# A change to a kernel

A Trainium2 kernel in raw Bass. Each change is traced through the code before it is run; then its result is given, and at the end why.

## The inputs

From the reference program:

~~~python
kernel_name = 'mk_decoder_postln_d1_seqx_r4_1db7b8'
~~~

The reference program's inputs, by name, type and shape:

~~~text
x: float32 [8, 512, 256]
ctx_1024: float32 [8, 512, 256]
L0_attn_Wq: float32 [256, 256]
L0_attn_Wkv: float32 [256, 512]
L0_attn_q_g: float32 [16]
L0_attn_q_b: float32 [16]
L0_attn_k_g: float32 [16]
L0_attn_k_b: float32 [16]
L0_attn_Wwin: float32 [256, 32]
L0_attn_bwin: float32 [32]
L0_attn_Wout: float32 [256, 256]
L0_ffn_router_w: float32 [8, 256]
L0_ffn_expert_w1: float32 [8, 1024, 256]
L0_ffn_expert_w2: float32 [8, 256, 1024]
~~~

## The kernel

This version passes the check below. Parts that the changes do not touch are left out, as marked.

~~~python
from contextlib import ExitStack
import concourse.bass as bass
from concourse import mybir
F32 = mybir.dt.float32
I32 = mybir.dt.int32
U32 = mybir.dt.uint32
BF16 = mybir.dt.bfloat16
F16 = mybir.dt.float16
ALU = mybir.AluOpType
ACT = mybir.ActivationFunctionType
AX = mybir.AxisListType
P = 128
B, L, E = 8, 512, 256
T = B * L
C = E // P
H, D = 16, 16
K = 17
R = K // 2
CHUNK = T // P
ROWS = CHUNK + 2 * R
GROUPS = 4
GROUP = CHUNK // GROUPS
PER = L // CHUNK
PARTS = ((0, 8), (8, 16), (16, 24), (24, 30), (30, 32))
LAG = 14
QKVW = 3 * E + 2 * H
EPS = 1e-5
SCALE = D ** -0.5
PENALTY = 1e4
W0 = (K + 1) // 2
ORDER = tuple(range(CHUNK - GROUP, CHUNK)) + tuple(range(CHUNK - GROUP))
X_QUAD = 4
K_PIECE = 2
K_PIECES = GROUP // K_PIECE
QT = L // P
TILES = T // P
MASKED = 1e10
LOW = 10856
# ... lines 39 to 44 stand in the diff
TOP_BITS = 15
X_BITS = 11
SLOTS = TOP * T // P + N_EXP
EXP_BITS = N_EXP.bit_length() - 1
PART = TOP * T // P // 4
AT_IDENT = 0
AT_REACH = AT_IDENT + P
AT_MASK = AT_REACH + K
AT_BELOW = AT_MASK + P
AT_COUNT = AT_BELOW + P
AT_TILE = AT_COUNT + P
AT_ROW = AT_TILE + TOP * TILES
AT_SPILL = AT_ROW + 1
N_CONST = AT_SPILL + 1
def host_consts():
    import numpy as np
    i, j = np.arange(P)[:, None], np.arange(P)[None, :]
    wide = lambda a: np.broadcast_to(a, (P, len(a)))
    parts = [
        i == j,
        wide(np.abs(np.arange(K) - R)),
        np.where(j > i, -MASKED, 0.0),
        i < j,
        wide(np.arange(P)),
        wide(np.arange(TOP * TILES)),
        i + 1.0,
        T + i * 1.0,
    ]
    return np.ascontiguousarray(np.concatenate(parts, axis=1).astype(np.float32))
def steps(eng, n, body, peeled=2, start=0, unrolled=2):
    first = max(start, peeled)
    for t in range(start, first):
        body(t, t % 2, t // 2)
    if first < n:
        with eng.Fori(first // unrolled, n // unrolled) as i:
            for v in range(unrolled):
                body(unrolled * i + v, v % 2, unrolled // 2 * i + v // 2)
def quads(eng, n, body, peeled=4):
    for t in range(peeled):
        body(t, t % 4, t // 4)
    with eng.Fori(peeled // 4, n // 4) as i:
        for v in range(4):
            body(4 * i + v, v, i)
def order_of_group(g):
    return (g + 1) % GROUPS
def past(t, k):
    return not isinstance(t, int) or t >= k
def group(ap, g):
    return ap[:, g * GROUP:(g + 1) * GROUP]
def row(ap, t):
    return ap[:, bass.ds(t, 1)]
def decoder_layer(nc, x, x_steps, ctx, ctx_t, Wq, Wkv, q_g, q_b, k_g, k_b, Wwin, bwin, Wout,
                  router_t, w1_t, w2_t, shape_consts, out):
    stack = ExitStack()
    with stack:
# ... lines 100 to 107 left out
        arena = sb("arena", [P, LOW + (CHUNK + 2 * ROWS) * E])
# ... lines 109 to 155 left out
        assert low_used["cross"] <= LOW - EW // 2
# ... lines 157 to 180 left out
        gates_t = carve(low, LOW - EW // 2 - P, P)
        is_slot = next_low("route", TOP * TILES, SLOTS).bitcast(BF16)
        assert low_used["route"] <= LOW - EW // 2
# ... lines 184 to 187 left out
        w_f32 = carve(big, 0, N_EXP, 2, EW)
        arena16 = arena[:, :].bitcast(F16)
        w_low = arena16[:, 2 * LOW:2 * LOW + 4 * N_EXP * EW].rearrange("p (e k x) -> p e k x", k=2, x=2 * EW)
        w_high = arena16[:, 2 * LOW - EW:2 * LOW - EW + 4 * N_EXP * EW].rearrange("p (e k x) -> p e k x", k=2, x=2 * EW)
        w_parts = arena16[:, 2 * LOW - EW:2 * LOW - EW + 4 * N_EXP * EW].rearrange("p (e k x) -> p e k x", k=4, x=EW)
        scale_at = rest_at + 2 * TOP * TILES
        scale_bits = carve(mid, scale_at, 8).bitcast(I32)
        w_scale = carve(mid, scale_at, 8)
        w1_scale, w2_scale, up_scale, hid_scale, y_scale1, y_scale2 = (w_scale[:, k:k + 1] for k in range(6))
# ... lines 197 to 207 left out
        assert low_used["experts"] <= LOW - EW // 2
# ... lines 209 to 361 left out
        w_high_made = sem("w_high_made")
        w_low_made = sem("w_low_made")
# ... lines 364 to 404 left out
        def _(sp):
# ... lines 406 to 448 left out
            def load_x_res(t, u, i):
                if past(t, 1):
                    sp.wait_ge(w_squared, 2 * t)
                for k, w in enumerate((w1_t, w2_t)):
                    parts = w.rearrange("e r c -> (e r c)").rearrange("(n p x) -> n p x", p=P, x=PIECE)
                    sp.dma_start(w_piece[:, k, :], parts[bass.ds(t, 1)].rearrange("a p x -> p (a x)")).then_inc(w_piece_loaded, 16)
                if past(t, 2):
                    sp.wait_ge(res_kept, t - 1)
                sp.dma_start(x_res[:, u, :], x_chunk[:, bass.ds(t, 1), :].rearrange("p a e -> p (a e)")).then_inc(x_res_loaded[u], 16)
# ... lines 458 to 464 left out
            def load_sequence(b, u, i):
# ... lines 466 to 473 left out
                sp.dma_start(x1_n[:, u], x1_seq[bass.ds(b, 1)].rearrange(rows_of, p=P)).then_inc(x1_loaded[u], 16)
                sp.dma_start(ctx_ts[:, u], ctx_t[bass.ds(b, 1)].rearrange("a (c p) l -> p (a c) l", p=P)).then_inc(ctx_loaded[u], 16)
                sp.dma_start(ctx_sb[:, u], ctx[bass.ds(b, 1)].rearrange(rows_of, p=P)).then_inc(ctx_loaded[u], 16)
                for k, (w, x) in enumerate(((w1_t, F), (w2_t, E))):
                    sp.dma_start(w_f32[:, bass.ds(b, 1), k, :].rearrange("p a (r x) -> p (a r) x", x=x),
                                 w[bass.ds(b, 1)].rearrange("a (r p) x -> p (a r) x", p=P)).then_inc(w_loaded, 16)
                if past(b, 1):
                    store_x2(b - 1, 1 - u)
            def store_x2(b, u):
                sp.wait_ge(x2_ready, QT * (b + 1))
                sp.dma_start(x2_seq[bass.ds(b, 1)].rearrange("a (t p) e -> p (a t) e", p=P),
                             x2[:, bass.ds(QT * b, QT), :]).then_inc(x2_stored[u], 16)
# ... lines 486 to 505 left out
        def _(pe):
# ... lines 507 to 527 left out
            def mix(t, u, i, products=av_prod, ready=av_ready):
                if past(t, 2):
                    pe.wait_ge(mixed_copied, t - 1)
                for half, (a, n) in enumerate(((0, W0), (W0, K - W0))):
                    pe.wait_ge(ready, 2 * t + half + 1 if ready is av_ready else half + 1)
                    for w in range(n):
                        for c in range(C):
                            last = nc.tensor.matmul(psum[:, u, c * P:(c + 1) * P], products[half][:, w, c * P:(c + 1) * P],
# ... lines 536 to 588 left out
                            last = nc.tensor.matmul(psum[:, 6 + q % 2, 0:E], probs_t[:, q % 2, k, :], ctx_sb[:, u, k, :],
                                                    start=(k == 0), stop=(k == q))
                        last.then_inc(av_done, 1)
                        if more and q == QT - 2:
                            pe.wait_ge(x1_loaded[1 - u], 16 * (i + u) + 16)
                            transpose_x1(1 - u, 0)
                        if more and q == QT - 1:
                            transpose_x1(1 - u, 1)
            def transpose_x2(b, b_u):
                pe.wait_ge(normed2, QT * (b + 1))
                for c in range(C):
                    for t in range(QT):
                        last = nc.tensor.transpose(psum[:, 6 + c, t * P:(t + 1) * P],
                                                   x1_n[:, b_u, t, c * P:(c + 1) * P], ident)
                last.then_inc(x2t_done, 1)
            def route(b):
                pe.wait_ge(x2t_copied, b + 1)
                for t in range(QT):
                    for c in range(C):
                        last = nc.tensor.matmul(psum[:, 7, t * N_EXP:(t + 1) * N_EXP], x2_t[:, c, t * P:(t + 1) * P],
                                                router_w[:, c, :], start=(c == 0), stop=(c == C - 1))
                last.then_inc(router_done, 1)
            pe.wait_ge(w_exps, 1)
            pe.wait_ge(x1_loaded[0], 16)
            for c in range(C):
                transpose_x1(0, c)
            steps(pe, B - 2, attend)
            attend(B - 2, 0, B // 2 - 1)
            attend(B - 1, 1, B // 2 - 1, more=False)
            pe.wait_ge(sum2_done, T // P)
            transpose_x2(B - 1, 1)
            route(B - 1)
            pe.wait_ge(picked_made, 1)
            nc.tensor.matmul(psum[:, 0, 0:TILES * N_EXP], consts[:, AT_BELOW:AT_BELOW + P],
                             picked.rearrange("p t n -> p (t n)"), start=True, stop=True)
            nc.tensor.matmul(psum[:, 1, 0:TILES * N_EXP], ones_pp[:, :],
                             picked.rearrange("p t n -> p (t n)"), start=True, stop=True).then_inc(counted, 1)
            for j in range(TOP * TILES):
                if j % PART == 0:
                    pe.wait_ge(rows_marked, j // PART + 1)
                    pe.wait_ge(slots_marked, j // PART + 1)
                last = nc.tensor.matmul(psum[:, 2, 0:2 * SLOTS], is_row[:, j, :], is_slot[:, j, :],
                                        start=(j == 0), stop=(j == TOP * TILES - 1))
            last.then_inc(table_done, 1)
# ... lines 633 to 639 stand in the diff
                pe.wait_ge(rows_loaded[v], 16 * i + 16)
                for c in range(C):
                    last = nc.tensor.transpose(psum[:, v % 2, c * P:(c + 1) * P], rows[:, v, c * P:(c + 1) * P], ident)
                last.then_inc(rows_t_done, 1)
            def up(u, e, j):
                dst = psum[:, 2 + 2 * u + j // 4, j % 4 * P:(j % 4 + 1) * P]
                for k, (w, x) in enumerate(((w_high, rows_hi), (w_high, rows_lo), (w_low, rows_hi))):
                    for c in range(C):
                        last = nc.tensor.matmul(dst, block_of(w, e, 0, c * F + j * P, P), x[:, u, c * P:(c + 1) * P],
                                                start=(k == 0 and c == 0), stop=(k == 2 and c == C - 1))
                return last
            def down(u, e, j):
                both = w_parts[:, bass.ds(e, 1), 2:4, j * E:(j + 1) * E].rearrange("p a k n -> p (a k) n")
                high = w_parts[:, bass.ds(e, 1), 2:3, j * E:(j + 1) * E].rearrange("p a k n -> p (a k) n")
                nc.tensor.matmul(psum[:, 6 + u, :], hid_hi[:, u, j * P:(j + 1) * P], both, start=(j == 0), stop=False,
                                 skip_group_check=True)
                return nc.tensor.matmul(psum[:, 6 + u, E:2 * E], hid_lo[:, u, j * P:(j + 1) * P], high, start=False,
                                        stop=(j == FB - 1), skip_group_check=True)
            def products(s, u, e_up, e_down):
                if e_up is not None:
                    pe.wait_ge(rows_low, s)
                if e_down is not None:
                    pe.wait_ge(hid_low, s - 2)
                    if past(s, 5):
                        pe.wait_ge(y_copied, s - 4)
                for j in range(FB):
                    if e_up is not None:
                        last_up = up(1 - u, e_up, j)
                    if e_down is not None:
                        last_down = down(1 - u, e_down, j)
                if e_up is not None:
                    last_up.then_inc(up_done, 1)
                if e_down is not None:
                    last_down.then_inc(down_done, 1)
            def expert(word, at):
                pair, second = divmod(at, 2)
                return (word >> (EXP_BITS * (second - 2 * pair))) & (N_EXP - 1)
            def load_word(i):
                return pe.value_load(slot_word[0:1, bass.ds(i, 1)], min_val=0, max_val=N_EXP ** 8 - 1)
            def four_lots(i):
                word = load_word(2 * i + 1)
                for v in range(4):
                    s, u = 4 * i + v, v % 2
                    transpose_rows(s, v, i)
# ... lines 684 to 693 left out
        def _(act):
# ... lines 695 to 709 left out
            def half_of(k):
                return slice(k * CHUNK // 2, (k + 1) * CHUNK // 2)
# ... lines 712 to 765 left out
            def square_weights(t, u, i):
                act.wait_ge(w_piece_loaded, 32 * t + 32)
                for k in range(2):
                    nc.scalar.activation(w_piece[:, k, :], w_piece[:, k, :], ACT.Square,
                                         accum_out=w_squares[:, k, bass.ds(t, 1)]).then_inc(w_squared, 1)
            def keep(t, u):
                act.wait_ge(res_summed, t + 1)
                nc.scalar.activation(row(q_all, t), x_res[:, u:u + 1, :], ACT.Copy,
                                     accum_out=res_sum[:, bass.ds(t, 1)]).then_inc(res_kept, 1)
            def take_mean(t):
                act.wait_ge(res_kept, t + 1)
                nc.scalar.activation(neg_mean[:, bass.ds(t, 1)], res_sum[:, bass.ds(t, 1)], ACT.Copy,
                                     scale=-1.0 / E).then_inc(res_mean_made, 1)
            def take_spread(t):
                act.wait_ge(res_mean_made, t + 1)
                if past(t, 1):
                    act.wait_ge(res_squared, t)
                nc.scalar.activation(squares_beside, q_all[:, bass.ds(t, 1), :].rearrange("p a e -> p (a e)"), ACT.Square,
                                     bias=neg_mean[:, bass.ds(t, 1)],
                                     accum_out=res_spread[:, bass.ds(t, 1)]).then_inc(res_squared, 1)
            def norm1(t):
                if not isinstance(t, int) or t % GROUP == 0:
                    act.wait_ge(norm1_shift, t // GROUP + 1)
                nc.scalar.activation(row(q_all, t), row(q_all, t), ACT.Identity, bias=mean1[:, bass.ds(t, 1)],
                                     scale=rstd1[:, bass.ds(t, 1)]).then_inc(x1_ready, 1)
            act.wait_ge(silu_done, CHUNK)
            act.wait_ge(q_ready, 2 * order_of_group(0) + 2)
            for t in range(2):
                copy_queries(t, t)
            square(CHUNK - 1, 1)
            win_silus(1)
            gates(0)
            win_sigmoids(1)
            head_roots(GROUPS - 1)
            gates(1)
            steps(act, LAG, window, LAG)
            steps(act, CHUNK - 2, window, LAG, LAG)
            for t in range(CHUNK - 2, CHUNK):
                window(t, t % 2, t // 2, more=False)
            for t in range(CHUNK - LAG, PARTS[2][1]):
                norm1(t)
            keep(CHUNK - 3, 1)
            take_mean(CHUNK - 4)
            mixed_out(CHUNK - 2, 0)
            take_spread(CHUNK - 4)
            take_mean(CHUNK - 3)
            take_spread(CHUNK - 3)
            mixed_out(CHUNK - 1, 1)
            keep(CHUNK - 2, 0)
            take_mean(CHUNK - 2)
            take_spread(CHUNK - 2)
            keep(CHUNK - 1, 1)
            take_mean(CHUNK - 1)
            take_spread(CHUNK - 1)
            def copy_x1t(b):
                for c in range(C):
                    act.wait_ge(x1t_done, 2 * b + c + 1)
                    if past(b, 2):
                        act.wait_ge(router_done, b - 1)
# ... lines 825 to 831 stand in the diff
                        act.wait_ge(pt_done, QT * b + t - 1)
                    elif past(b, 1):
                        act.wait_ge(pt_done, QT * b + t - 1)
                    nc.scalar.activation(probs[:, t % 2, 0:(t + 1) * P], psum[:, t, 0:(t + 1) * P], ACT.Exp,
                                         bias=bias2[:, u, t:t + 1], scale=1.0 / E ** 0.5,
                                         accum_out=row_sum[:, u, t:t + 1]).then_inc(exp2_done, 1)
                def copy(t):
                    act.wait_ge(pt_done, QT * b + t + 1)
                    if t < 2 and past(b, 1):
                        act.wait_ge(router_done, b)
                    if t >= 2:
                        act.wait_ge(av_done, QT * b + t - 1)
                    elif past(b, 1):
                        act.wait_ge(av_done, QT * b + t - 1)
                    nc.scalar.activation(probs_t[:, t % 2, 0:t + 1, :], psum[:, 4 + t % 2, 0:(t + 1) * P].rearrange(
                        "p (k n) -> p k n", n=P), ACT.Copy).then_inc(pt_copied, 1)
                if past(b, 1):
                    keep_x2(b - 1, 1 - u)
                    x2_transposed(b - 1)
# ... lines 851 to 872 stand in the diff
            def x2_transposed(b):
                act.wait_ge(x2t_done, b + 1)
                nc.scalar.activation(x2_t[:, :, :], psum[:, 6:8, :], ACT.Copy).then_inc(x2t_copied, 1)
            act.wait_ge(x1_last, CHUNK - PARTS[3][0])
            copy_x1t(0)
# ... lines 878 to 888 stand in the diff
            def lot(s, v, i):
                u = v % 2
                act.wait_ge(rows_t_done, s + 1)
                nc.scalar.activation(rows_hi[:, u, :], psum[:, u, 0:E], ACT.Copy, scale=2.0 ** X_BITS).then_inc(rows_high, 1)
                if past(s, 3):
                    result_beside(s - 3, (v + 1) % 4, i if v == 3 else i - 1)
                if past(s, 1):
                    gelu(s - 1, 1 - u)
            def result_beside(s, v, i):
                u = v % 2
                act.wait_ge(down_done, s + 1)
                act.wait_ge(gate_loaded[v], 16 * i + 16)
                if past(s, 2):
                    act.wait_ge(y_copied, s - 1)
                nc.scalar.activation(y_side[:, u, :], psum[:, 6 + u, E:2 * E], ACT.Identity,
                                     scale=gate_col[:, v, :]).then_inc(y_beside, 1)
            def gelu(s, u):
                act.wait_ge(up_done, s + 1)
                if past(s, 2):
                    act.wait_ge(hid_low, s - 1)
                nc.scalar.activation(hid[:, u, :].rearrange("p (h f) -> p h f", h=2), psum[:, 2 + 2 * u:4 + 2 * u, :], ACT.Gelu,
                                     scale=up_scale).then_inc(gelu_done, 1)
            for i in range(TOP * TILES // PART):
                act.wait_ge(slot_tiles, i + 1)
                nc.scalar.activation(is_slot[:, i * PART:(i + 1) * PART, SLOTS:], is_slot[:, i * PART:(i + 1) * PART, SLOTS:],
                                     ACT.Copy, scale=consts[:, AT_ROW:AT_ROW + 1]).then_inc(slots_marked, 1)
            act.wait_ge(gates_turned, 1)
            nc.scalar.activation(gates_t[0:TOP * TILES, :], psum[0:TOP * TILES, 3, 0:P], ACT.Copy).then_inc(gates_copied, 1)
            act.wait_ge(routed, 1)
            quads(act, SLOTS, lot, 8)
            result_beside(SLOTS - 3, 1, SLOTS // 4 - 1)
            gelu(SLOTS - 1, 1)
            result_beside(SLOTS - 2, 2, SLOTS // 4 - 1)
            result_beside(SLOTS - 1, 3, SLOTS // 4 - 1)
            def norm3(g, u, v):
                if g >= 2:
                    act.wait_ge(out_stored[u], 16 * (g // 2))
                act.wait_ge(shift3_made, g + 1)
                for t in range(QT):
                    nc.scalar.activation(out_rows[:, u, t, :], sum3[:, v, t, :], ACT.Identity, bias=mean3[:, v, t:t + 1],
                                         scale=rstd3[:, v, t:t + 1]).then_inc(out_ready, 1)
                act.wait_ge(out_ready, QT * (g + 1))
                act.dma_start(out_group[g].rearrange("(p t) e -> p t e", p=P),
                              out_rows[:, u]).then_inc(out_stored[u], 16)
# ... lines 933 to 935 left out
        def _(pool):
# ... lines 937 to 951 left out
            def queries_of(j, half):
                n = j * GROUP + half * GROUP // 2
                return q_all[:, ORDER[n]:ORDER[n] + GROUP // 2, :]
            def scale_queries(j, half):
                pool.wait_ge(gained, GROUP * (j + 1))
                pool.wait_ge(rstd_heads, j + 1)
                part = queries_of(j, half).rearrange("p s (h d) -> p s h d", d=D)
                rstd = query_rstd[:, j % 2, half * GROUP // 2:(half + 1) * GROUP // 2, :]
                nc.gpsimd.tensor_tensor(part, part, rstd.unsqueeze(3).to_broadcast([P, GROUP // 2, H, D]),
                                        ALU.mult).then_inc(q_scaled, 1)
            def shift_queries(j, half):
                pool.wait_ge(q_scaled, 2 * j + half + 1)
                part = queries_of(j, half).rearrange("p s (h d) -> p (s h) d", d=D)
                nc.gpsimd.tensor_tensor(part, part, biases[:, 0:1, :].to_broadcast([P, GROUP // 2 * H, D]),
# ... lines 966 to 976 left out
            def weigh_values(t, u):
# ... lines 978 to 981 left out
                for half, (a, n) in enumerate(((0, W0), (W0, K - W0))):
                    if past(t, 1):
                        pool.wait_ge(av_used, 2 * t + half - 1)
                    values = v_all[:, bass.ds(t + a, n), :].rearrange("p w (h d) -> p w h d", d=D)
                    weights = prob[:, u, :].rearrange("p (h w) -> p w h", w=K)[:, a:a + n, :].unsqueeze(3)
                    weights = weights.to_broadcast([P, n, H, D])
                    nc.gpsimd.tensor_tensor(av_prod[half][:, :, :].rearrange("p w (h d) -> p w h d", d=D),
# ... lines 989 to 994 left out
            def window(t, u, i):
                pool.wait_ge(peak_found, t + 1)
                scores = score[:, u, :].rearrange("p (h w) -> p h w", w=K)
                nc.gpsimd.tensor_tensor(scores, scores, peak[:, u, :].unsqueeze(2).to_broadcast([P, H, K]),
                                        ALU.subtract).then_inc(score_ready, 1)
# ... lines 1000 to 1028 left out
            for i in range(TOP * TILES // PART):
                pool.wait_ge(slot_hits, i + 1)
                pairs = slice(i * PART, (i + 1) * PART)
# ... lines 1032 to 1037 left out
            def fetch_rows(s, v):
                if s >= 4:
                    pool.wait_ge(rows_t_done, s - 3)
                nc.gpsimd.indirect_dma_start(rows[:, v, :], None, x2_dram, bass.IndirectOffsetOnAxis(slot_src[:, s:s + 1], 0)
                                             ).then_inc(rows_loaded[v], 16)
            def fetch_gates(s, v):
# ... lines 1044 to 1047 left out
                nc.gpsimd.indirect_dma_start(gate_col[:, v, :], None, gate_dram, bass.IndirectOffsetOnAxis(slot_pair[:, s:s + 1], 0)
                                             ).then_inc(gate_loaded[v], 16)
            def send(s, v):
# ... lines 1051 to 1053 left out
                nc.gpsimd.indirect_dma_start(sum_dram, bass.IndirectOffsetOnAxis(slot_dst[:, s:s + 1], 0), y_rows[:, v, :], None,
# ... lines 1055 to 1065 left out
        def _(dve):
# ... lines 1067 to 1069 left out
            def moments(st, mean, var, count):
                done(nc.vector.tensor_tensor(mean, st[:, :, 1], st[:, :, 4], ALU.subtract), moment_step, 4 * count + 1)
# ... lines 1072 to 1121 left out
            def add_win_bias(k):
                half = slice(k * CHUNK // 2, (k + 1) * CHUNK // 2)
                dve.wait_ge(silu_done, half.stop)
                nc.vector.tensor_tensor(win[:, half, :], win[:, half, :], bias_beside.unsqueeze(1).to_broadcast(
# ... lines 1126 to 1134 left out
            def gate_args(k, r):
                if r == 0:
                    dve.wait_ge(width_done, 3 * k + 3)
                ins = nc.vector.scalar_tensor_tensor(gate[:, k * CHUNK // 2:(k + 1) * CHUNK // 2, :, r], sharp, float(r), edge,
                                                     ALU.mult, ALU.subtract)
# ... lines 1140 to 1186 left out
            def window(t, u, i, gate_at):
                dve.wait_ge(q_beside, t + 1)
                queries = q_psum[:, u:u + 1, :].to_broadcast([P, K, E])
                nc.vector.tensor_tensor(qk_prod[:, :].rearrange("p (w c) -> p w c", c=E), queries,
                                        k_all[:, bass.ds(t, K), :], ALU.mult).then_inc(qk_multiplied, 1)
# ... lines 1192 to 1239 left out
            for half, (a, n) in enumerate(((0, W0), (W0, K - W0))):
                values = v_all[:, CHUNK - 1 + a:CHUNK - 1 + a + n, :].rearrange("p w (h d) -> p w h d", d=D)
                weights = raw.rearrange("p (h w) -> p w h", w=K)[:, a:a + n, :].unsqueeze(3).to_broadcast([P, n, H, D])
                nc.vector.tensor_tensor(av_last[half].rearrange("p w (h d) -> p w h d", d=D), values, weights,
                                        ALU.mult).then_inc(last_av_ready, 1)
            def norm_rows(part):
                a, z = PARTS[part]
                dve.wait_ge(norm1_shift, part + 1)
                for t in range(a, z):
                    nc.vector.tensor_scalar(q_all[:, t, :], q_all[:, t, :], rstd1[:, t:t + 1], mean1[:, t:t + 1], ALU.mult,
                                            ALU.add).then_inc(x1_last, 1)
            norm_rows(3)
            dve.wait_ge(w_squared, 2 * CHUNK).then_inc(dve_waited, 1)
            nc.vector.tensor_reduce(w_sum[:, :], w_squares[:, :, :], op=ALU.add, axis=AX.X).then_inc(w_summed, 1)
            norm_rows(4)
            dve.wait_ge(w_total, 1)
            done(nc.vector.tensor_copy(w_sum[:, :], psum[:, 0, 0:2]), w_exps, 1)
            done(nc.vector.tensor_scalar(w_exp, w_sum[:, :].bitcast(I32), F32_MANT, None, ALU.logical_shift_right), w_exps, 2)
            done(nc.vector.tensor_scalar(w_exp, w_exp, F32_BIAS + 2, None, ALU.add), w_exps, 3)
            done(nc.vector.tensor_scalar(w_exp, w_exp, 1, None, ALU.logical_shift_right), w_exps, 4)
            hid_bits = TOP_BITS - (E.bit_length() - 1) // 2
            for col, k, sign, add in ((0, 0, -1, 2 * F32_BIAS + TOP_BITS), (1, 1, -1, 2 * F32_BIAS + TOP_BITS),
                                      (2, 0, 1, -X_BITS - TOP_BITS), (3, 0, -1, 2 * F32_BIAS + hid_bits),
                                      (4, 0, 1, -hid_bits), (5, 1, 1, -TOP_BITS)):
                nc.vector.tensor_scalar(scale_bits[:, col:col + 1], w_exp[:, k:k + 1], sign, add, ALU.mult, ALU.add).then_inc(w_exps, 1)
            dve.wait_ge(w_exps, 10)
            nc.vector.tensor_scalar(scale_bits[:, 0:6], scale_bits[:, 0:6], F32_MANT, None, ALU.logical_shift_left).then_inc(w_scaled, 1)
            def attend(b, u, i, more=True):
                def mask(t):
                    dve.wait_ge(s_done, QT * b + t + 1)
                    diag = psum[:, t, t * P:(t + 1) * P]
                    nc.vector.tensor_tensor(diag, diag, consts[:, AT_MASK:AT_MASK + P], ALU.add).then_inc(masked, 1)
                def find_peak(t):
                    dve.wait_ge(masked, QT * b + t + 1)
                    nc.vector.tensor_reduce(top_peak[:, u, t:t + 1], psum[:, t, 0:(t + 1) * P], op=ALU.max,
                                            axis=AX.X).then_inc(peak_found2, 1)
                def scale_peaks(half):
                    part = slice(half * QT // 2, (half + 1) * QT // 2)
                    dve.wait_ge(peak_found2, QT * b + part.stop)
                    nc.vector.tensor_scalar(bias2[:, u, part], top_peak[:, u, part], -1.0 / E ** 0.5, None,
                                            ALU.mult).then_inc(peak_ready, 1)
                mask(0)
                mask(1)
                if past(b, 1):
                    norm2(b - 1, 1 - u)
                find_peak(0)
                find_peak(1)
# ... lines 1287 to 1300 stand in the diff
                    nc.vector.scalar_tensor_tensor(x1_n[:, u, t, :], psum[:, 6 + t % 2, 0:E], inv_row[:, u, t:t + 1],
# ... lines 1302 to 1313 stand in the diff
                    nc.vector.tensor_scalar(x1_n[:, u, t, :], x1_n[:, u, t, :], mean2[:, u, t:t + 1], rstd2[:, u, t:t + 1],
                                            ALU.subtract, ALU.mult).then_inc(normed2, 1)
            def choose(b, u):
                dve.wait_ge(router_done, b + 1)
                nc.vector.tensor_copy(logits[:, u].rearrange("p t n -> p (t n)"), psum[:, 7, 0:QT * N_EXP]).then_inc(logits_copied, 1)
                dve.wait_ge(logits_copied, b + 1).then_inc(dve_waited, 1)
                for t in range(QT):
                    nc.vector.max(top8[:, u, t, :], logits[:, u, t, :]).then_inc(top_found, 1)
                dve.wait_ge(top_found, QT * (b + 1)).then_inc(dve_waited, 1)
                for t in range(QT):
                    nc.vector.max_index(where8[:, u, t, :].bitcast(U32), top8[:, u, t, :], logits[:, u, t, :]).then_inc(where_found, 1)
                dve.wait_ge(where_found, QT * (b + 1))
                nc.vector.tensor_copy(top_v[:, :, bass.ds(QT * b, QT)], top8[:, u, :, 0:TOP].rearrange("p t k -> p k t"))
                nc.vector.tensor_copy(top_i[:, :, bass.ds(QT * b, QT)],
                                      where8[:, u, :, 0:TOP].bitcast(U32).rearrange("p t k -> p k t")).then_inc(top_kept, 1)
            steps(dve, B - 2, attend)
# ... lines 1330 to 1336 stand in the diff
            nc.vector.tensor_tensor(top_v[:, 1, :], top_v[:, 1, :], top_v[:, 0, :], ALU.subtract).then_inc(gap_made, 1)
            count = consts[:, AT_COUNT:AT_COUNT + P]
            done(nc.vector.tensor_tensor(chosen, top_i.unsqueeze(3).to_broadcast([P, TOP, TILES, N_EXP]),
# ... lines 1340 to 1346 stand in the diff
            done(nc.vector.tensor_copy(upto[0], tile_count), scan_step, n_scan)
            at, hop = 0, 1
            while hop < TILES:
                nc.vector.tensor_copy(upto[1 - at][:, 0:hop, :], upto[at][:, 0:hop, :])
                n_scan += 1
                done(nc.vector.tensor_tensor(upto[1 - at][:, hop:, :], upto[at][:, hop:, :], upto[at][:, 0:TILES - hop, :],
                                             ALU.add), scan_step, n_scan)
                at, hop = 1 - at, 2 * hop
            n_lots = 0
            def lots_done(ins):
                nonlocal n_lots
                n_lots += 1
                done(ins, lots_step, n_lots)
            lots_done(nc.vector.tensor_scalar(lots_i, upto[at][:, TILES - 1, :], float(P - 1), None, ALU.add))
            lots_done(nc.vector.tensor_scalar(lots_i, lots_i, P.bit_length() - 1, None, ALU.logical_shift_right))
            lots_done(nc.vector.tensor_copy(lots_n, lots_i))
            lots_done(nc.vector.tensor_copy(lots[:, 0, :], lots_n))
            now, hop = 0, 1
            while hop < N_EXP:
                nc.vector.tensor_copy(lots[:, 1 - now, 0:hop], lots[:, now, 0:hop])
                lots_done(nc.vector.tensor_tensor(lots[:, 1 - now, hop:], lots[:, now, hop:], lots[:, now, 0:N_EXP - hop], ALU.add))
                now, hop = 1 - now, 2 * hop
            lots_end = lots[:, now, :]
            done(nc.vector.tensor_tensor(place, upto[at], tile_count, ALU.subtract), place_made, 1)
            done(nc.vector.tensor_tensor(place, place, psum[:, 0, 0:TILES * N_EXP].rearrange("p (t n) -> p t n", n=N_EXP),
                                         ALU.add), place_made, 2)
            lots_done(nc.vector.tensor_tensor(lots_n, lots_end, lots_n, ALU.subtract))
            lots_done(nc.vector.tensor_scalar(lots_n, lots_n, float(P), None, ALU.mult))
            done(nc.vector.tensor_tensor(place, place, lots_n.unsqueeze(1).to_broadcast([P, TILES, N_EXP]), ALU.add), place_made, 3)
            done(nc.vector.tensor_tensor(placed, chosen, place.unsqueeze(1).to_broadcast([P, TOP, TILES, N_EXP]), ALU.mult),
                 spot_step, 2)
            done(nc.vector.tensor_reduce(spot, placed, op=ALU.add, axis=AX.X), spot_step, 3)
            done(nc.vector.tensor_copy(spot_i[:, 0], spot), spot_step, 4)
            nc.vector.tensor_scalar(spot_i[:, 1], spot_i[:, 0], P.bit_length() - 1, None, ALU.logical_shift_right).then_inc(spot_step, 1)
            dve.wait_ge(spot_step, 5)
            done(nc.vector.tensor_scalar(spot_i[:, 0], spot_i[:, 0], P - 1, None, ALU.bitwise_and), spot_step, 6)
            flat = "p k t -> p (k t)"
            nc.vector.tensor_copy(spot_slot, spot_i[:, 1].rearrange(flat)).then_inc(spot_back, 1)
            done(nc.vector.tensor_copy(spot_row, spot_i[:, 0].rearrange(flat)), spot_back, 2)
            n_pairs = TOP * TILES
            dve.wait_ge(count_beside, 1)
            for part in range(0, n_pairs, PART):
                nc.vector.tensor_tensor(is_slot[:, part:part + PART, SLOTS:],
                                        spot_slot[:, part:part + PART].unsqueeze(2).to_broadcast([P, PART, SLOTS]),
                                        count_psum[:, 0:SLOTS].unsqueeze(1).to_broadcast([P, PART, SLOTS]),
                                        ALU.is_equal).then_inc(slot_hits, 1)
            for part in range(0, n_pairs, PART):
                nc.vector.tensor_tensor(is_row[:, part:part + PART, :],
                                        spot_row[:, part:part + PART].unsqueeze(2).to_broadcast([P, PART, P]),
# ... lines 1396 to 1400 left out
            half = SLOTS // 2
            words, word_sum = slot_f[:, 1, 0:half], slot_f[:, 1, half:]
# ... lines 1403 to 1405 left out
            for back in (1, 2, 3):
                done(nc.vector.scalar_tensor_tensor(word_sum[:, back:], words[:, 0:half - back], float(N_EXP ** (2 * back)),
                                                    word_sum[:, back:], ALU.mult, ALU.add), past_made, 5 + back)
            done(nc.vector.tensor_copy(slot_word, word_sum), past_made, 9)
            dve.wait_ge(gap_exp, 1)
            done(nc.vector.tensor_scalar(top_v[:, 0, :], top_v[:, 1, :], 1.0, None, ALU.add), gates_made, 1)
            done(nc.vector.reciprocal(top_v[:, 0, :], top_v[:, 0, :]), gates_made, 2)
            done(nc.vector.tensor_tensor(top_v[:, 1, :], top_v[:, 1, :], top_v[:, 0, :], ALU.mult), gates_made, 3)
            nc.vector.tensor_scalar(top_v, top_v, y_scale1, y_scale2, ALU.mult, ALU.mult).then_inc(gates_made, 1)
            dve.wait_ge(table_done, 1)
            n_slot = 0
            def slot_done(ins):
                nonlocal n_slot
                n_slot += 1
                done(ins, slot_step, n_slot)
            slot_done(nc.vector.tensor_copy(slot_f[:, 3, :], psum[:, 2, SLOTS:2 * SLOTS]))
            slot_done(nc.vector.scalar_tensor_tensor(slot_f[:, 1, :], psum[:, 2, 0:SLOTS], float(P), slot_f[:, 3, :],
                                                     ALU.mult, ALU.add))
            slot_done(nc.vector.tensor_scalar(slot_f[:, 2, :], slot_f[:, 1, :], 0.0, None, ALU.is_equal))
            slot_done(nc.vector.tensor_tensor(slot_f[:, 3, :], slot_f[:, 1, :], slot_f[:, 2, :], ALU.add))
            slot_done(nc.vector.tensor_scalar(slot_pair, slot_f[:, 3, :], -1.0, None, ALU.add))
            slot_done(nc.vector.tensor_scalar(slot_src, slot_pair, T - 1, None, ALU.bitwise_and))
            nc.vector.scalar_tensor_tensor(slot_dst, slot_f[:, 2, :], consts[:, AT_SPILL:AT_SPILL + 1], slot_src, ALU.mult,
                                           ALU.add).then_inc(routed, 1)
            def lot(s, v, i):
                u = v % 2
                dve.wait_ge(rows_high, s + 1)
                nc.vector.scalar_tensor_tensor(rows_lo[:, u, :], psum[:, u, 0:E], 2.0 ** X_BITS, rows_hi[:, u, :], ALU.mult,
                                               ALU.subtract).then_inc(rows_low, 1)
                if past(s, 3):
                    result_out(s - 3, (v + 1) % 4, i if v == 3 else i - 1)
                if past(s, 1):
                    split_hidden(s - 1, 1 - u)
            def split_hidden(s, u):
                dve.wait_ge(gelu_done, s + 1)
                if past(s, 2):
                    dve.wait_ge(down_done, s - 1)
                done(nc.vector.tensor_scalar(hid_hi[:, u, :], hid[:, u, :], hid_scale, None, ALU.mult), hid_high, s + 1)
                nc.vector.scalar_tensor_tensor(hid_lo[:, u, :], hid[:, u, :], hid_scale, hid_hi[:, u, :], ALU.mult,
                                               ALU.subtract).then_inc(hid_low, 1)
            def result_out(s, v, i):
                dve.wait_ge(down_done, s + 1)
                if past(s, 4):
                    dve.wait_ge(y_added, 16 * (s - 3))
                dve.wait_ge(gate_loaded[v], 16 * i + 16)
# ... lines 1451 to 1457 stand in the diff
            split_hidden(SLOTS - 1, 1)
            result_out(SLOTS - 2, 2, SLOTS // 4 - 1)
            result_out(SLOTS - 1, 3, SLOTS // 4 - 1)
            def finish(g, u, v):
                dve.wait_ge(y_loaded[v], 16 * (g // 4) + 16)
                for t in range(QT):
                    nc.vector.bn_stats(stats3[:, u, t, :], sum3[:, v, t, :]).then_inc(stats3_done, 1)
                if g:
                    shift3(g - 1, (g - 1) % 4)
                dve.wait_ge(stats3_done, QT * (g + 1))
                if g >= 4:
                    dve.wait_ge(out_ready, QT * (g - 3))
                moments(stats3[:, u], mean3[:, v, :], rstd3[:, v, :], B + g)
            def shift3(g, v):
                dve.wait_ge(rstd_ready, B + g + 1)
                nc.vector.scalar_tensor_tensor(mean3[:, v, :], mean3[:, v, :], -1.0, rstd3[:, v, :], ALU.mult,
                                               ALU.mult).then_inc(shift3_made, 1)
            for g in range(TILES // QT):
                finish(g, g % 2, g % 4)
            shift3(TILES // QT - 1, (TILES // QT - 1) % 4)
def kernel(x, ctx_1024, L0_attn_Wq, L0_attn_Wkv, L0_attn_q_g, L0_attn_q_b, L0_attn_k_g, L0_attn_k_b, L0_attn_Wwin,
           L0_attn_bwin, L0_attn_Wout, L0_ffn_router_w, L0_ffn_expert_w1, L0_ffn_expert_w2):
    import numpy as np
    import concourse.bacc as bacc
    from concourse.bass_utils import run_bass_kernel_spmd
    laid = np.ascontiguousarray
    tokens = np.asarray(x).reshape(T, E)
    ctx = np.asarray(ctx_1024)
    arrays = {
        "x": laid(tokens),
        "x_steps": laid(tokens.reshape(P, CHUNK, E).transpose(1, 2, 0)),
        "ctx": laid(ctx),
        "ctx_t": laid(ctx.transpose(0, 2, 1)),
        "Wq": laid(L0_attn_Wq), "Wkv": laid(L0_attn_Wkv),
        "q_g": laid(L0_attn_q_g), "q_b": laid(L0_attn_q_b), "k_g": laid(L0_attn_k_g), "k_b": laid(L0_attn_k_b),
        "Wwin": laid(L0_attn_Wwin), "bwin": laid(L0_attn_bwin), "Wout": laid(L0_attn_Wout),
        "router_t": laid(np.asarray(L0_ffn_router_w).T),
        "w1_t": laid(np.asarray(L0_ffn_expert_w1).transpose(0, 2, 1)),
        "w2_t": laid(np.asarray(L0_ffn_expert_w2).transpose(0, 2, 1)),
        "shape_consts": host_consts(),
    }
    nc = bacc.Bacc("TRN2", target_bir_lowering=False, num_devices=1)
    aps = {n: nc.dram_tensor(n, a.shape, mybir.dt.from_np(a.dtype), kind="ExternalInput").ap() for n, a in arrays.items()}
    out = nc.dram_tensor("out", (T, E), F32, kind="ExternalOutput").ap()
# ... lines 1502 to 1504 left out
~~~

## The check

Each version is built for the chip and then run in the instruction-level simulator with its race detector on. The run must end, and the outputs must be finite and agree with the reference within bounds. A version can fail by a data race, a semaphore race, a deadlock, NaN or inf, wrong values, a read of memory that it has not written, or a refusal by the build. The simulator fills memory that was never written with NaN and refuses most reads of bytes that still belong to an earlier tile.

## Change 1, to the kernel above

~~~diff
--- before.py
+++ after.py
@@ -39,6 +39,7 @@
 N_EXP, TOP, F = 8, 2, 1024
 FB = F // P
 EW = C * F
+HALF = EW // 2
 PIECES = CHUNK
 PIECE = N_EXP * EW // PIECES
 F32_BIAS, F32_MANT = 127, 23
@@ -633,7 +634,7 @@
             pe.wait_ge(gates_made, 4)
             nc.tensor.transpose(psum[0:TOP * TILES, 3, 0:P], top_v.rearrange("p k t -> p (k t)"), ident).then_inc(gates_turned, 1)
             pe.wait_ge(routed, 1)
-            pe.wait_ge(w_low_made, 2 * N_EXP)
+            pe.wait_ge(w_low_made, 4 * N_EXP)
             def block_of(w, e, k, at, n):
                 return w[:, bass.ds(e, 1), k, at:at + n].rearrange("p a n -> p (a n)")
             def transpose_rows(s, v, i):
@@ -825,7 +826,7 @@
                     nc.scalar.activation(x1_t[:, c, :], psum[:, 4 + c, :], ACT.Copy).then_inc(tok_copied, 1)
             def attend(b, u, i, more=True):
                 if past(b, 2):
-                    high_part(b - 2, 1)
+                    high_parts(b - 2, 1)
                 def exp(t):
                     act.wait_ge(peak_ready, 2 * b + t // (QT // 2) + 1)
                     if t >= 2:
@@ -851,22 +852,28 @@
                 exp(0)
                 exp(1)
                 if past(b, 1):
-                    high_part(b - 1, 0)
+                    high_part(b - 1, 0, 0)
                 copy(0)
                 exp(2)
                 copy(1)
+                if past(b, 1):
+                    high_part(b - 1, 0, 1)
                 exp(3)
                 copy(2)
                 copy(3)
                 if more:
                     copy_x1t(b + 1)
-            def high_part(e, k):
+            def high_part(e, k, half):
                 act.wait_ge(w_scaled, 1)
                 act.wait_ge(w_loaded, 32 * e + 32)
                 if k or past(e, 1):
-                    act.wait_ge(w_low_made, 2 * e + k)
-                nc.scalar.activation(w_high[:, bass.ds(e, 1), k, 0:EW], w_f32[:, bass.ds(e, 1), k, :],
+                    act.wait_ge(w_low_made, 2 * (2 * e + k))
+                part = slice(half * HALF, (half + 1) * HALF)
+                nc.scalar.activation(w_high[:, bass.ds(e, 1), k, part], w_f32[:, bass.ds(e, 1), k, part],
                                      ACT.Copy, scale=w_scale[:, k:k + 1]).then_inc(w_high_made, 1)
+            def high_parts(e, k):
+                high_part(e, k, 0)
+                high_part(e, k, 1)
             def keep_x2(b, u):
                 act.wait_ge(normed2, QT * (b + 1))
                 nc.scalar.activation(x2[:, bass.ds(QT * b, QT), :], x1_n[:, u], ACT.Copy).then_inc(x2_ready, QT)
@@ -878,11 +885,11 @@
             steps(act, B - 2, attend)
             attend(B - 2, 0, B // 2 - 1)
             attend(B - 1, 1, B // 2 - 1, more=False)
-            high_part(N_EXP - 2, 1)
+            high_parts(N_EXP - 2, 1)
             keep_x2(B - 1, 1)
             x2_transposed(B - 1)
-            high_part(N_EXP - 1, 0)
-            high_part(N_EXP - 1, 1)
+            high_parts(N_EXP - 1, 0)
+            high_parts(N_EXP - 1, 1)
             nc.scalar.activation(count_psum, consts[:, AT_COUNT:AT_COUNT + P], ACT.Copy).then_inc(count_beside, 1)
             act.wait_ge(gap_made, 1)
             nc.scalar.activation(top_v[:, 1, :], top_v[:, 1, :], ACT.Exp).then_inc(gap_exp, 1)
@@ -1287,14 +1294,15 @@
                 mask(2)
                 scale_peaks(0)
                 if past(b, 2):
-                    low_part(b - 2, 1)
+                    low_part(b - 2, 1, 0)
                 mask(3)
                 find_peak(2)
                 find_peak(3)
                 scale_peaks(1)
+                if past(b, 2):
+                    low_part(b - 2, 1, 1)
                 if past(b, 1):
                     choose(b - 1, 1 - u)
-                    low_part(b - 1, 0)
                 for t in range(QT):
                     dve.wait_ge(av_done, QT * b + t + 1)
                     done(nc.vector.reciprocal(inv_row[:, u, t:t + 1], row_sum[:, u, t:t + 1]), inv2_made, QT * b + t + 1)
@@ -1302,12 +1310,20 @@
                                                    x1_n[:, u, t, :], ALU.mult, ALU.add).then_inc(sum2_done, 1)
                     dve.wait_ge(sum2_done, QT * b + t + 1)
                     nc.vector.bn_stats(stats2[:, u, t, :], x1_n[:, u, t, :]).then_inc(stats2_done, 1)
+                    if t < 2 and past(b, 1):
+                        low_part(b - 1, 0, t)
                 dve.wait_ge(stats2_done, QT * (b + 1))
                 moments(stats2[:, u], mean2[:, u, :], rstd2[:, u, :], b)
-            def low_part(e, k):
-                dve.wait_ge(w_high_made, 2 * e + k + 1)
-                nc.vector.scalar_tensor_tensor(w_low[:, bass.ds(e, 1), k, 0:EW], w_f32[:, bass.ds(e, 1), k, :], w_scale[:, k:k + 1],
-                                               w_high[:, bass.ds(e, 1), k, 0:EW], ALU.mult, ALU.subtract).then_inc(w_low_made, 1)
+            def low_part(e, k, half):
+                dve.wait_ge(w_high_made, 2 * (2 * e + k) + half + 1)
+                if half:
+                    dve.wait_ge(w_low_made, 2 * (2 * e + k) + 1)
+                part = slice(half * HALF, (half + 1) * HALF)
+                nc.vector.scalar_tensor_tensor(w_low[:, bass.ds(e, 1), k, part], w_f32[:, bass.ds(e, 1), k, part], w_scale[:, k:k + 1],
+                                               w_high[:, bass.ds(e, 1), k, part], ALU.mult, ALU.subtract).then_inc(w_low_made, 1)
+            def low_parts(e, k):
+                low_part(e, k, 0)
+                low_part(e, k, 1)
             def norm2(b, u):
                 dve.wait_ge(rstd_ready, b + 1)
                 for t in range(QT):
@@ -1330,7 +1346,7 @@
             attend(B - 2, 0, B // 2 - 1)
             attend(B - 1, 1, B // 2 - 1, more=False)
             norm2(B - 1, 1)
-            low_part(N_EXP - 2, 1)
+            low_parts(N_EXP - 2, 1)
             choose(B - 1, 1)
             dve.wait_ge(top_kept, B)
             dve.wait_ge(x2_ready, QT * B)
@@ -1340,7 +1356,7 @@
                                          count[:, 0:N_EXP].unsqueeze(1).unsqueeze(1).to_broadcast([P, TOP, TILES, N_EXP]),
                                          ALU.is_equal), spot_step, 1)
             nc.vector.tensor_tensor(picked, chosen[:, 0], chosen[:, 1], ALU.add).then_inc(picked_made, 1)
-            low_part(N_EXP - 1, 0)
+            low_parts(N_EXP - 1, 0)
             dve.wait_ge(counted, 1)
             tile_count = psum[:, 1, 0:TILES * N_EXP].rearrange("p (t n) -> p t n", n=N_EXP)
             n_scan = 1
@@ -1451,7 +1467,7 @@
                 dve.wait_ge(y_beside, s + 1)
                 nc.vector.scalar_tensor_tensor(y_rows[:, v, :], psum[:, 6 + v % 2, 0:E], gate_col[:, v, :], y_side[:, v % 2, :],
                                                ALU.mult, ALU.add).then_inc(y_copied, 1)
-            low_part(N_EXP - 1, 1)
+            low_parts(N_EXP - 1, 1)
             dve.wait_ge(routed, 1)
             quads(dve, SLOTS, lot, 8)
             result_out(SLOTS - 3, 1, SLOTS // 4 - 1)
~~~

### Trace

1. The hunks, in order.
 - `HALF = EW // 2` = 1024, with EW = C*F = 2048.
 - PE waits `w_low_made` for `4 * N_EXP` = 32 instead of 16.
 - ACT `attend`: `high_parts(b - 2, 1)` at the start. `high_part(b - 1, 0, 0)` stays after exp(1), and `high_part(b - 1, 0, 1)` comes after copy(1).
 - ACT `high_part` takes a half; its wait becomes `2 * (2 * e + k)`.
 - ACT tail: three `high_parts` calls.
 - DVE `attend`: `low_part(b - 2, 1, 0)` after scale_peaks(0), `low_part(b - 2, 1, 1)` after scale_peaks(1). `low_part(b - 1, 0)` moves into the output loop at t = 0 and 1.
 - DVE `low_part` takes a half, with an extra wait on `w_low_made`.
 - DVE tail: low_parts(6,1), low_parts(7,0), low_parts(7,1).
 No PSUM bank, DMA or allocation changes.

2. Layout. Number block n = 2e+k. Slot n of `w_f32` is 2048 fp32, 8192 bytes. `w_low` starts at `2 * LOW` in fp16 with row `2 * EW`, so w_low(n) is bytes 0..4096 of slot n, taking `w_f32` to begin at LOW (the definition of `big` is left out). `w_high` starts EW fp16 earlier, so w_high(n) is bytes 4096..8192 of slot n-1. `w_parts` agrees: parts 2 and 3 of e are high(e,1) and low(e,1).
 In halves:
 - high(n,0) reads bytes 0..4096 of slot n and writes 4096..6144 of slot n-1.
 - high(n,1) reads 4096..8192 of slot n and writes 6144..8192 of slot n-1.
 - low(n,0) reads 0..4096 and writes 0..2048 of slot n.
 - low(n,1) reads 4096..8192 and writes 2048..4096 of slot n.

3. Does low(n,1) overwrite fp32 that low(n,0) still reads? Bytes 2048..4096 are read by low(n,0), on the same engine. The Trainium skill's VectorE page warns that back-to-back instructions need a semaphore for such dependencies in at least the read-after-write case, so engine order is not relied on here. `if half: dve.wait_ge(w_low_made, 2 * (2 * e + k) + 1)` is met only once low(n,0) has completed: 2n earlier increments plus its own. Closed.

4. Does low(n,0) overwrite what ACT still reads? Bytes 0..2048 are read only by high(n,0). The wait `2 * (2 * e + k) + half + 1` = 2n+1 covers it. For low(n,1) the value is 2n+2, so both high halves are done. Both counts demand every earlier increment, and only ACT increments `w_high_made`. high(n,1) may run beside low(n,0): it reads 4096..8192 of slot n and writes slot n-1, while low(n,0) touches 0..4096 of slot n and reads 4096..6144 of slot n-1. Disjoint.

5. Does high(n) overwrite fp32 of slot n-1 that is still needed? Its target is read by high(n-1,1) and low(n-1,1). `act.wait_ge(w_low_made, 2 * (2 * e + k))` = 2n is met by all lows of blocks 0..n-1, and low(n-1,1) itself waited for high(n-1,1). For n = 0 the wait is skipped and the target lies below LOW, where the printed asserts keep the `cross`, `route` and `experts` regions under `LOW - EW // 2`. The first trip, b = 1, has e = 0 as an integer, so `past(e, 1)` is false as before. Closed.

6. Within one instruction, low(n,0) reads at 4i and writes at 2i, so the write trails the read, as the full-length form did. low(n,1) has its output entirely below its fp32 input. Both are fp16 outputs in SBUF with the same `[P,1]` scale, and the slices are [P,1,1024] for all operands. Legal and equal in shape.

7. Order of the counts. ACT: b=1 does n=0; b=2 does n=1 then n=2; b=3 does 3, 4; b=7 does 11, 12; the tail does 13, 14, 15. DVE follows the same block order, half 0 before half 1. The Fori covers b = 2..5, then 6 and 7 are written out. Block n therefore always begins with count 2n on both semaphores. The final total is 32, matching PE's `4 * N_EXP`.

8. Deadlock, ACT start of attend(b): high(b-2,1) has n = 2b-3 and waits low ≥ 4b-6. The lows of block (b-2,0) were issued in DVE's attend(b-1) at t = 0 and 1. Can that DVE point be reached? At t = 0 it needs `av_done` for row 0, thus copy(0), and ACT issues high(b-2,0,0) before copy(0). At t = 1 it needs `av_done` for row 1, thus copy(1), and high(b-2,0,1) directly follows copy(1); its own low wait was already met by half 0. No later ACT work is needed. Closed.

9. Deadlock, the new tight spot: `high_part(b - 1, 0, 0)`, before copy(0), waits low ≥ 4(b-1), which includes low(b-2,1,1). That now sits after mask(3), find_peak(2), find_peak(3) and scale_peaks(1). So ACT is held before copy(0) until PE has made score block 3 and DVE has masked it. Does PE need copy(0) first? The start of PE's attend is left out. Score blocks use banks 0 to 3, one per t, probability transposes banks 4 and 5, and outputs banks 6 and 7, so block 3 shares no bank with a copy(0) consumer. Block 2 is certainly made before any exp, because mask(2) precedes scale_peaks(0). Transposes of rows 0 and 1 need only exp(0) and exp(1), issued before the held instruction. `route(b - 1)` needs `x2_transposed(b - 1)`, also before it. A cycle would require score 3 behind an output product, which no printed line indicates. The deciding order is unseen; the printed lines show no cycle.

10. Other DVE work between: low(b-2,1,1) waits high ≥ 2(2b-3)+2, done at ACT's attend start. `choose(b - 1)` follows with router_done, which does not rest on copy(0). Removing the old low_part after choose also removes its wait on `w_high_made`. Does the reciprocal of `row_sum` depend on it? It waits `av_done`, which follows the copy and hence the exp that wrote row_sum. Nothing lost.

11. The loop at t = 0 and 1 places low_part after `bn_stats`. Moments still wait `stats2_done`, and the next row waits its own `av_done`. PE's output product of row 2 is not blocked, since sum2_done is incremented before low_part.

12. Tail. ACT high_parts(6,1) waits 26: the lows of block 12 come from DVE's attend(7). high_parts(7,0) waits 28: DVE does low_parts(6,1) right after norm2, whose needs come from DVE itself and the unprinted rstd step. choose(7) needs the router, thus `x2_transposed(B - 1)`, issued by ACT before high_parts(7,0). high_parts(7,1) waits 30, met by low_parts(7,0) after picked_made. `count_beside` comes after that on ACT, and DVE's wait for it comes after low_parts(7,0). low_parts(7,1) waits 31 and 32. No cycle.

13. Loads: every high half waits `32 * e + 32`. The added second-half wait at k = 0 comes later than the first with the same value, and the k = 1 waits were already later still. `high_parts` and `low_parts` are defined before any call of attend. The parameter `half` is local.

14. Weighing: the riskiest new access is low(n,1) writing over fp32 bytes 2048..4096, closed by `dve.wait_ge(w_low_made, 2 * (2 * e + k) + 1)`. The remaining doubt is PE's unseen order of score 3 against output 0 in step 9, and any unprinted wait on these two semaphores. The forecast is a pass.

Verdict before the run: it passes the check (chance of passing: 88 in 100).

### Result

The version passed the check. It also gave the right result on a Trainium2 chip.

## Why change 1 passed

A near version failed with a data race:

~~~text
RaceCondition: Single-core race (core 0)
WRITE(arena) without proper synchronization with prior op READ(arena) which is DVE instruction #784, but this WRITE is only synchronized with DVE instructions through #779.
[cut]
~~~

From that version to this one:

~~~diff
--- before.py
+++ after.py
@@ -1317,4 +1317,6 @@
             def low_part(e, k, half):
                 dve.wait_ge(w_high_made, 2 * (2 * e + k) + half + 1)
+                if half:
+                    dve.wait_ge(w_low_made, 2 * (2 * e + k) + 1)
                 part = slice(half * HALF, (half + 1) * HALF)
                 nc.vector.scalar_tensor_tensor(w_low[:, bass.ds(e, 1), k, part], w_f32[:, bass.ds(e, 1), k, part], w_scale[:, k:k + 1],
~~~

The easiest place to break is the fp32 that the second low half overwrites. Taking `w_f32` to begin at `LOW` (the base of `big` is left out), the first low half of a block reads bytes 0 to 4096 of its 8192-byte slot, and the second writes fp16 into bytes 2048 to 4096. Both are DVE instructions. `dve.wait_ge(w_high_made, 2 * (2 * e + k) + half + 1)` orders the second behind ACT, not behind the first DVE read.

The added `dve.wait_ge(w_low_made, 2 * (2 * e + k) + 1)` is met only when that read has completed. The near version differs by this wait alone. Its message reports a WRITE to `arena` against an earlier READ by DVE #784, synchronized with DVE only through #779. The pair is likely two halves called back to back in `low_parts`, since in `attend` later DVE waits stand between the halves; the message does not name the write.

The kernel before the change read and wrote each block in one instruction, so no such pair existed. The rule comes from the message read with the differing lines: the checker does not take DVE issue order as ordering a write behind a read. The VectorE page measures only stale read-after-write on the chip; no chip run of the near version is shown.

The trace in hindsight. The forecast was right. Step 3 decided it: it found the overlap at bytes 2048 to 4096 and closed it with the wait on `w_low_made`, the very line the near version lacks. The slot bytes, block order 0 to 15, waits 26, 28, 30, 31 and 32 and the total of 32 recount correctly. Step 9 rested on the left-out start of PE's `attend` for the order of score block 3 against output 0, and step 2 on the left-out base of `big`. The pass settles that step 9's order makes no deadlock, and that no unprinted wait on the two semaphores kept an old count that broke the run.

To carry over. When one in-place conversion that narrows its elements is split into several instructions on VectorE, check whether a later piece writes bytes an earlier piece reads, and look for a completion wait between them, not only for waits on the other engine.
